# A change to a kernel

A Trainium2 kernel in raw Bass. Each change is traced through the code before it is run; then its result is given, and at the end why.

## The inputs

The reference program's inputs, by name, type and shape:

~~~text
x: float32 [6250, 256]
src: int32 [106250]
dst: int32 [106250]
L0_gnn_W_layer: float32 [256, 256]
L0_gnn_b_layer: float32 [256]
L0_gnn_w_a1: float32 [1, 256]
L0_gnn_b_a1: float32 [1]
L0_gnn_w_a2: float32 [1, 256]
L0_gnn_b_a2: float32 [1]
L0_mix_W_qkv: float32 [256, 768]
L0_mix_b_qkv: float32 [768]
L0_mix_W_out: float32 [256, 256]
L0_mix_b_out: float32 [256]
L0_ffn_router_w: float32 [8, 256]
L0_ffn_w1: float32 [8, 682, 256]
L0_ffn_w2: float32 [8, 256, 682]
L0_ffn_w3: float32 [8, 682, 256]
~~~

## The kernel

This version passes the check below. Parts that the changes do not touch are left out, as marked.

~~~python
from contextlib import ExitStack
import concourse.bass as bass
from concourse import mybir
ALU = mybir.AluOpType
ACT = mybir.ActivationFunctionType
AX = mybir.AxisListType
F32 = mybir.dt.float32
I32 = mybir.dt.int32
BF16 = mybir.dt.bfloat16
P = 128
N = 6250
C = 256
E = 106250
NT = 49
LAST = N - 48 * P
NB = 7
SW = NB * P
# ... lines 18 to 24 left out
GT = 880
G = 4
NG = GT // G
RING = 8
# ... lines 29 to 31 left out
F = 682
# ... lines 33 to 36 left out
LATE = 2
# ... lines 38 to 42 left out
def build(nc, x, src, dst, w_h, w_hT, b_h, w_a, b_a, w_qkv, w_vT, b_qkv, w_out, b_out, b_cols, w_router, w13, w2, out):
    assert (E + NBK * 127) // P <= GT <= SW and ROWS6 < PAD0 and (2 * N + NE * 127) // P <= MT
    ctx = ExitStack()
    with ctx:
        def sem(name):
            return ctx.enter_context(nc.semaphore(name))
        psum_all = ctx.enter_context(nc.psum_tensor("psum", [P, 8 * 512], F32))
# ... lines 50 to 60 left out
        def take(region, width, dt=F32, parts=P):
            a = at[region]
            at[region] += width
            assert at[region] <= ends[region], (region, dict(at))
            v = arena[0:parts, a:a + width]
            return v if dt == F32 else v.bitcast(dt)
# ... lines 67 to 69 left out
        ident, ones, before, iota = take(4, P), take(4, P), take(4, P), take(4, P)
        zeros = take(4, 2 * TW)
        iota_i = take(4, P, I32)
        a12 = take(4, 2 * NT)
        shift = take(4, 1)
        valid = take(4, NT)
        small = take(4, 64)
# ... lines 77 to 79 left out
        zero_i = take(4, NE, I32)
        router = take(4, 2 * NE)
        token_i = take(4, NT, I32)
        spare_i, spare = take(4, 1, I32), take(4, 1)
# ... lines 84 to 89 stand in the diff
        sign_out = [r[:, h * SW // 2:(h + 1) * SW // 2].bitcast(BF16) for r in turn_r for h in range(2)]
        keys = take(1, SW, I32)
        bound = take(1, NBK)
        above = take(1, NBK + 1)
# ... lines 94 to 101 left out
        pad_step = take(1, 1)
        hist = take(1, NT)
        scan = take(1, 2 * (64 + NT))
# ... lines 105 to 111 stand in the diff
        wcat = take(2, 2 * WW)
        wnat = take(2, 2 * C)
        wa_sb = take(2, 4)
# ... lines 115 to 117 left out
        ones_b = take(2, P // 2, BF16)
        at_p = at[2]
        psum = [psum_all[:, i * 512:(i + 1) * 512] for i in range(8)]
# ... lines 121 to 125 left out
        for j in range(3):
            n = len(range(j, NT, 3))
            again[f"x2_out{j}"] = (f"h_out{j}", 16 * n)
# ... lines 129 to 132 left out
        for new, old_ in (("y_done", "h_done"), ("yo_ready", "h_taken"), ("gate_done", "qk_done"), ("mid_done", "vo_done"),
                          ("xs_turned", "q2_turned"), ("xst_ready", "q2t_ready"), ("up_done", "xn_turned"),
                          ("logits_done", "kn_ready"), ("xn2t_ready", "xnt_ready"), ("x2_ready", "base_ready")):
# ... lines 136 to 138 left out
        def S(name):
            name = again.get(name, (name, 0))[0]
            if name not in s:
                s[name] = sem(name)
            return s[name]
# ... lines 144 to 152 left out
        def phase(eng, k):
            eng.drain().then_inc(S("stage_done"), 1)
            eng.wait_ge(S("stage_done"), 5 * k)
# ... lines 156 to 170 left out
        lane_i = take(2, NT, I32)
# ... lines 172 to 180 left out
        a1_rows = take(2, P)
        a1t_at = at[4]
        a1t, same = take(4, GT), take(4, GT)
        bt_i = take(4, GT, I32)
        tile_f, tile_i = same, bt_i
        restart(2)
        acc = arena[:, R1:R1 + ACC_W]
        col_all = take(2, GT, I32)
        lane_all = take(2, GT, I32)
        lane_row = take(2, GT // 2, BF16)
        iota_b = take(2, P // 2, BF16)
        at[5], ends[5] = R3 + (NE - LATE) * 4 * F, R4
        rows_in = [take(2, G * TW) for _ in range(RING - 2)] + [take(5, G * TW) for _ in range(2)]
        hot = [take(5, G * P // 2, BF16) for _ in range(RING)]
# ... lines 195 to 203 left out
        alpha = [take(2, G) for _ in range(RING)]
# ... lines 205 to 249 left out
        tcmp = psum_all[:, 0:P * NE]
# ... lines 251 to 255 left out
            return t[j] if isinstance(j, int) else t[bass.ds(j, 1), :, :].rearrange("a p c -> (a p) c")
        block = ctx.enter_context(nc.Block())
        from_here = dict(at)
# ... lines 259 to 264 stand in the diff
        PIECES, BATCH = 5, 5
        SLOTS = PIECES * NT + 7
        LANE, GAP, EARLY = 10, 6, 2
        class Slots:
            def __init__(self, emit):
                self.emit, self.n = emit, 0
            def __call__(self, count):
                for _ in range(min(count, SLOTS - self.n)):
# ... lines 273 to 282 left out
        def first_sync(sp):
            sp.wait_ge(S("edges_cleared"), 1)
            for to, of in ((row_t, src), (col_t, dst)):
                sp.dma_start(to[:, 0:HEAD // P], of[0:HEAD].rearrange("(p t) -> p t", p=P)).then_inc(S("edges_in"), 16)
                sp.dma_start(to[0:ROWS6, HEAD // P:SW], of[HEAD:HEAD + ROWS6 * P].rearrange("(p t) -> p t", p=ROWS6))\
# ... lines 288 to 312 left out
            sp.dma_start(table_d[DUMMY:DUMMY + 1, :], zeros[0:1, 0:TW]).then_inc(S("cleared"), 16)
            sp.dma_start(out[NT * P:, :], zeros[:, 0:C]).then_inc(S("cleared"), 16)
            table_tiles = table_d[0:NT * P, :].rearrange("(t p) c -> t p c", p=P)
            sp.dma_start(xs_d[NE * REGION:NE * REGION + P, :], zeros[:, 0:TW]).then_inc(S("cleared"), 16)
            for i in range(NT):
                sp.wait_ge(S("h_taken"), i + 1)
                sp.dma_start(table_tiles[i], hb[i % 3][:, 0:TW]).then_inc(S(f"h_out{i % 3}"), 16)
                sp.wait_ge(S("base_ready"), i + 1)
# ... lines 321 to 323 left out
                sp.wait_ge(S("q2t_ready"), i + 1)
# ... lines 325 to 328 left out
            for j in range(3):
                n = len(range(j, NT, 3))
                sp.wait_ge(S(f"h_out{j}"), 16 * n)
                sp.wait_ge(S(f"base_out{j}"), 16 * n)
                sp.wait_ge(S(f"q2t_out{j}"), 16 * n)
            sp.wait_ge(S("cleared"), 16 * 3)
        def first_pool(pool):
            pool.iota(iota_i[:, :], pattern=[[1, P]], base=0, channel_multiplier=0)
            pool.iota(lane_ci[:, :], pattern=[[1, 1]], base=0, channel_multiplier=1)
            pool.memset(above[:, 0:1], float(SW))
            pool.memset(above[:, NBK:NBK + 1], float(2 * (SW * P - E) - SW * P) / P)
            pool.memset(spread[:, :], 0.0).then_inc(S("iota_ready"), 1)
            pool.iota(lane_i[:, :], pattern=[[P, NT]], base=0, channel_multiplier=1).then_inc(S("pool_lanes"), 1)
            pool.memset(ident[:, :], 0.0)
            pool.memset(before[:, :], 1.0).then_inc(S("pool_set"), 1)
            pool.wait_ge(S("pool_set"), 1)
            pool.affine_select(out=ident[:, :], in_=ident[:, :], compare_op=ALU.not_equal, fill=1.0, base=0,
# ... lines 346 to 357 left out
            for i in range(NT):
                pool.wait_ge(S("h_taken"), i + 1)
                pool.tensor_copy(a12[:, 2 * i:2 * i + 2], hb[i % 3][:, C + 1:C + 3]).then_inc(S("a12_ready"), 1)
        def first_tensor(pe):
            mm = nc.tensor.matmul
            wo = wout_sb.rearrange("p (k n) -> p k n", k=2)
            def fold():
                pe.wait_ge(S("weights_in"), 16 * 11)
                for c in range(2):
                    for j in range(2):
                        mm(psum[4][:, c * C:(c + 1) * C], wvt_sb[:, j * C + c * P:j * C + c * P + P], wo[:, j, :],
                           start=(j == 0), stop=(j == 1))
                for c in range(2):
                    for j in range(2):
                        mm(psum[5][:, 2 * c:2 * c + 2], wnat[:, j * C + c * P:j * C + c * P + P], wa_sb[:, 2 * j:2 * j + 2],
                           start=(j == 0), stop=(j == 1))
                for j in range(2):
                    mm(psum[6][:, 0:C], b_col[:, j:j + 1].to_broadcast([P, P]), wo[:, j, :], start=(j == 0), stop=(j == 1))
                for j in range(2):
                    last = mm(psum[7][:, 0:2], b_col[:, 2 + j:3 + j].to_broadcast([P, P]), wa_sb[:, 2 * j:2 * j + 2],
                              start=(j == 0), stop=(j == 1))
                last.then_inc(S("folded"), 1)
                mm(gram_ps, ident[:, :], zeros[:, 0:512], start=True, stop=False, skip_group_check=True)
                mm(ksum_ps, ident[:, :], zeros[:, 0:4], start=True, stop=False, skip_group_check=True)
            def piece(s):
                i = tile_at(s, 1)
                if i is not None:
                    pe.wait_ge(S("xn_ready"), i + 1)
                    if i > 0:
                        pe.wait_ge(S("xnt_ready"), i)
                    nc.tensor.transpose(xnt_ps[:, 0:P], xn[i % 4][:, 0:P], ident[:, :])
                    nc.tensor.transpose(xnt_ps[:, P:C], xn[i % 4][:, P:C], ident[:, :]).then_inc(S("xn_turned"), 1)
                i = tile_at(s, 11)
                if i is not None:
                    pe.wait_ge(S("kn_ready"), i + 1)
                    pe.wait_ge(S("kn2_ready"), i + 1)
                    for c in range(2):
                        mm(gram_ps[:, c * C:(c + 1) * C], xn[i % 4][:, c * P:(c + 1) * P], kn[i % 2][:, :],
                           start=False, stop=False, skip_group_check=True)
                    for c in range(2):
                        mm(ksum_ps[:, c:c + 1], kn[i % 2][:, c * P:(c + 1) * P], ones[:, 0:1],
                           start=False, stop=False, skip_group_check=True)
                    for c in range(2):
                        last = mm(ksum_ps[:, 2 + c:3 + c], kn2[i % 2][:, c * P:(c + 1) * P], ones[:, 0:1],
                                  start=False, stop=False, skip_group_check=True)
                    last.then_inc(S("gram_done"), 1)
                i = tile_at(s, 7)
                if i is not None:
                    pe.wait_ge(S("q2_ready"), i + 1)
                    pe.wait_ge(S("base_ready"), i + 1)
                    nc.tensor.transpose(q2t_ps[:, 0:P], q2[i % 2][:, 0:P], ident[:, :])
                    nc.tensor.transpose(q2t_ps[:, P:C], q2[i % 2][:, P:C], ident[:, :]).then_inc(S("q2_turned"), 1)
                i = tile_at(s, 3)
                if i is not None:
                    pe.wait_ge(S("xnt_ready"), i + 1)
                    if i > 0:
                        pe.wait_ge(S("k2_ready"), i)
                        pe.wait_ge(S("q2_ready"), i)
                    mm(qk_ps, ones_b[:, :], bias_parts[:, QK:QK + 2 * C], start=True, stop=False)
                    for c in range(2):
                        last = mm(qk_ps, xnt[i % 2][:, c * P:(c + 1) * P], wc[:, c, QK:QK + 2 * C], start=False, stop=(c == 1))
                    last.then_inc(S("qk_done"), 1)
                i = tile_at(s, 4)
                if i is not None:
                    if i > 0:
                        pe.wait_ge(S("h_taken"), i)
                    for c in range(2):
                        last = mm(h_ps[:, 0:HW], xnt[i % 2][:, c * P:(c + 1) * P], wc[:, c, H0:H0 + HW], start=(c == 0), stop=(c == 1))
                    last.then_inc(S("h_done"), 1)
                i = tile_at(s, 5)
                if i is not None:
                    if i > 0:
                        pe.wait_ge(S("base_ready"), i)
                        pe.wait_ge(S("q2t_ready"), i)
                    mm(vo_ps, ones_b[:, :], bias_parts[:, VO:VO + C], start=True, stop=False)
                    for c in range(2):
                        last = mm(vo_ps, xnt[i % 2][:, c * P:(c + 1) * P], wc[:, c, VO:VO + C], start=False, stop=(c == 1))
                    last.then_inc(S("vo_done"), 1)
            slots = Slots(piece)
            def turn_all(to, of, sem):
                for b in range(NB):
                    last = nc.tensor.transpose(to[:, b * P:(b + 1) * P], of[:, b * P:(b + 1) * P], ident[:, :])
# ... lines 440 to 447 left out
            slots(LANE)
            pe.wait_ge(S("spread_ready"), 1)
            mm(sums_ps[:, NT:NT + 1], spread[:, :], ones[:, 0:1], start=True, stop=True)
            mm(sums_ps[:, 0:NT], ones[:, :], spread[:, PAD0:PAD0 + NT], start=True, stop=True).then_inc(S("hist_sums"), 1)
# ... lines 452 to 465 stand in the diff
                if b > 4:
                    act.wait_ge(S("hist_ready"), b - 4)
                a(sign_out[b % 4], row_f[:, :], ACT.Sign, bias=bound[:, b:b + 1], accum_out=above[:, b:b + 1])\
# ... lines 469 to 474 left out
            def piece(s):
# ... lines 476 to 479 left out
                if i is not None:
                    act.wait_ge(S("norms_ready"), 2 * (i // BATCH) + 2)
                    if i > 3:
                        act.wait_ge(S("gram_done"), i - 3)
# ... lines 484 to 486 left out
                if i is not None:
# ... lines 488 to 490 left out
                    a(k2[i % 2][:, :], qk_ps[:, C:2 * C], ACT.Square, accum_out=k2s[:, i:i + 1]).then_inc(S("k2_ready"), 1)
                i = tile_at(s, 5)
                if i is not None:
# ... lines 494 to 497 left out
                    a(q2[i % 2][:, :], qk_ps[:, 0:C], ACT.Square, accum_out=q2s[:, i:i + 1]).then_inc(S("q2_ready"), 1)
                i = tile_at(s, 6)
                if i is not None:
                    act.wait_ge(S("q2_ready"), i + 1)
# ... lines 502 to 505 left out
                if i is not None:
# ... lines 507 to 509 left out
                    a(xnt[i % 2][:, :], xnt_ps, ACT.Copy).then_inc(S("xnt_ready"), 1)
                i = tile_at(s, 8)
                if i is not None:
# ... lines 513 to 515 left out
                    a(q2t[i % 3], q2t_ps, ACT.Copy).then_inc(S("q2t_ready"), 1)
                i = tile_at(s, 9)
                if i is not None:
                    act.wait_ge(S("kn_ready"), i + 1)
                    if i > 1:
                        act.wait_ge(S("gram_done"), i - 1)
                    a(kn2[i % 2][:, :], kn[i % 2][:, :], ACT.Square).then_inc(S("kn2_ready"), 1)
            slots = Slots(piece)
# ... lines 524 to 530 left out
            for j in range(LANE):
                slots(1)
# ... lines 533 to 537 left out
            for k in range(8, 18):
                D = 1 << (k - 8)
                R = turn_r[0]
                slots(EARLY)
                act.wait_ge(S("rows_turned"), 2 * (k - 8) + 1)
                if D < P:
                    a(halves(R[:, 0:512], D, 1), halves(rows_ps[:, 0:512], D, 1), ACT.Copy)
                elif D == P:
                    a(halves(R[:, 0:512], D, 1), halves(rows_ps[:, 0:512], D, 1), ACT.Copy)
                elif D == 2 * P:
                    a(R[:, 256:512], rows_ps[:, 256:512], ACT.Copy)
                else:
                    a(R[:, 384:512], rows_ps[:, 384:512], ACT.Copy)
                act.wait_ge(S("rows_turned"), 2 * (k - 8) + 2)
                if D < P:
                    last = a(halves(R[:, 512:SW], D, 1), halves(rows_ps[:, 512:SW], D, 1), ACT.Copy)
                elif D == P:
                    last = a(R[:, 640:SW], rows_ps[:, 640:SW], ACT.Copy)
                elif D == 2 * P:
                    last = a(R[:, 640:SW], rows_ps[:, 640:SW], ACT.Copy)
                else:
                    last = a(R[:, 512:SW], rows_ps[:, 512:SW], ACT.Copy)
                last.then_inc(S("rows_lifted"), 1)
                slots(GAP - EARLY + k - 7)
                T = turn_t[0]
                slots(EARLY)
                act.wait_ge(S("cols_turned"), 2 * (k - 8) + 1)
                a(halves(T[:, 0:512], 64, 1), halves(cols_ps[:, 0:512], 64, 1), ACT.Copy)
                act.wait_ge(S("cols_turned"), 2 * (k - 8) + 2)
# ... lines 567 to 572 stand in the diff
                dve.wait_ge(S(f"x_in{i % XR}"), 16 * (i // XR) + 16)
                if i > 0:
                    dve.wait_ge(S("stats_done"), i)
                v.bn_stats(st6[i % 2][:, :], x_in[i % XR][:, :]).then_inc(S("ln_steps"), 1)
# ... lines 577 to 585 left out
            def fold():
# ... lines 587 to 589 left out
                v.tensor_scalar(valid[:, :], lane_i[:, :], float(N), None, ALU.is_lt)
                for c in range(2):
                    v.tensor_reduce(mean_w[:, 2 * c:2 * c + 2], wc[:, c, QK:QK + 2 * C].rearrange("p (m n) -> p m n", m=2), AX.X, ALU.add)
                o(v.tensor_reduce(mean_w[:, 4:6], bias[:, QK:QK + 2 * C].rearrange("p (m n) -> p m n", m=2), AX.X, ALU.add))
# ... lines 594 to 624 left out
            def piece(s):
                i = tile_at(s, 5)
                if i is not None:
# ... lines 628 to 630 left out
                    if i > 2:
                        dve.wait_ge(S(f"h_out{i % 3}"), 16 * (i // 3))
                        dve.wait_ge(S("a12_ready"), i - 2)
                    v.tensor_tensor(hb[i % 3][:, :], h_ps[:, 0:HW], bias[:, H0:H0 + HW], ALU.add).then_inc(S("h_taken"), 1)
                i = tile_at(s, 6)
                if i is not None:
# ... lines 637 to 639 left out
                    v.tensor_tensor(base[i % 3], vo_ps, x_in[i % XR][:, :], ALU.add).then_inc(S("base_ready"), 1)
                i = tile_at(s, 7)
                if i is not None:
                    dve.wait_ge(S("k2_ready"), i + 1)
# ... lines 644 to 650 left out
                if i is not None:
                    dve.wait_ge(S("k_steps"), k_steps(i + 1))
                    if i > 1:
                        dve.wait_ge(S("gram_done"), i - 1)
# ... lines 655 to 662 left out
            slots = Slots(piece)
            v.memset(row_t[:, HEAD // P:SW], LAST_KEY - 63 * P)
            v.memset(col_t[:, HEAD // P:SW], DUMMY).then_inc(S("edges_cleared"), 1)
            v.memset(ones[:, :], 1.0).then_inc(S("ones_ready"), 1)
# ... lines 667 to 672 left out
            v.tensor_scalar(bound[:, :], iota[:, 0:NBK], -float(P), 0.5, ALU.mult, ALU.add)
            for j in range(7):
                last = v.tensor_scalar(bits_i[:, j:j + 1], lane_ci[:, :], j, 1, ALU.logical_shift_right, ALU.bitwise_and)
# ... lines 676 to 684 left out
            o(v.tensor_scalar(pad_step[:, :], lane_c[:, :], 256.0, float(P - 256 * PAD0 - LAST_KEY), ALU.mult, ALU.add))
# ... lines 686 to 689 left out
            o(v.tensor_scalar(pad_on[:, 0:1], bits[:, 0:1], float(1 - P), float(P - 1), ALU.mult, ALU.add))
# ... lines 691 to 694 left out
            o(v.tensor_scalar(key_t[:, :], row_t[:, :], 0x1f80, None, ALU.bitwise_and))
            dve.wait_ge(S("v_steps"), o.n)
            o(v.scalar_tensor_tensor(key_t[:, :], key_t[:, :], float(KEY_BASE), row_t[:, :], ALU.add, ALU.add))
            dve.wait_ge(S("v_steps"), o.n)
            o(v.tensor_scalar(key_t[:, :], key_t[:, :], 13, None, ALU.logical_shift_left))
            dve.wait_ge(S("v_steps"), o.n)
            o(v.tensor_tensor(key_t[:, :], key_t[:, :], col_t[:, :], ALU.bitwise_or))
            dve.wait_ge(S("v_steps"), o.n)
            def firsts():
                o(v.tensor_scalar(tiles_i[:, :], sums[:, 0:NT], float(P - 1), None, ALU.add))
                dve.wait_ge(S("v_steps"), o.n)
                o(v.tensor_scalar(tiles_i[:, :], tiles_i[:, :], 7, None, ALU.logical_shift_right))
# ... lines 707 to 716 left out
                v.tensor_copy(first[:, NT:2 * NT], scan[:, side * W + 64:side * W + W])
                v.tensor_tensor(first[:, 0:NT], scan[:, side * W + 64:side * W + W], tiles_i[:, :], ALU.subtract)\
                    .then_inc(S("first_ready"), 1)
                dve.wait_ge(S("first_ready"), 1)
            def negate(ap, by=-1.0):
                return v.tensor_scalar(ap, ap, by, None, ALU.mult)
            def exchange(to, of, lo, hi, pieces):
                v.tensor_tensor(lo(to), lo(of), hi(of), ALU.min)
                o(v.tensor_tensor(hi(to), lo(of), hi(of), ALU.max))
                slots(pieces)
                dve.wait_ge(S("v_steps"), o.n)
            def lift(to, ps, lo, hi, pieces):
                v.tensor_tensor(lo(to), lo(ps), hi(to), ALU.min)
                o(v.tensor_tensor(hi(to), lo(ps), hi(to), ALU.max))
                slots(pieces)
# ... lines 732 to 737 stand in the diff
            turn, done = 0, 0
            for k in range(1, 8):
                for j in range(k - 1, -1, -1):
# ... lines 741 to 751 left out
                elif k == 6:
# ... lines 753 to 765 left out
            o(v.tensor_scalar(pad_n[:, :], pad_n[:, :], P - 1, None, ALU.bitwise_and))
            dve.wait_ge(S("v_steps"), o.n)
            o(v.tensor_scalar(pad_n[:, :], pad_n[:, :], -1.0, float(P), ALU.mult, ALU.add))
            dve.wait_ge(S("v_steps"), o.n)
            o(v.tensor_scalar(pad_n[:, :], pad_n[:, :], P - 1, None, ALU.bitwise_and))
# ... lines 771 to 773 left out
            o(v.tensor_scalar(pad_on[:, :], pad_seq[:, :], pad_count[:, :], pad_step[:, :], ALU.is_lt, ALU.mult))
            dve.wait_ge(S("v_steps"), o.n)
            o(v.tensor_scalar(pad_key[:, :], pad_on[:, :], float(LAST_KEY + KEY_BASE), None, ALU.add))
# ... lines 777 to 779 left out
            o(v.tensor_scalar(cur[PAD0:P, HEAD // P:SW], pad_key[PAD0:P, :].bitcast(F32), flip[PAD0:P, 6:7], None, ALU.mult))
# ... lines 781 to 784 left out
            for k in range(8, 18):
                D = 1 << (k - 8)
                to = turn_r[0]
# ... lines 788 to 794 stand in the diff
                elif D == 2 * P:
                    lift(to, rows_ps, lambda x: x[:, 512:640], lambda x: x[:, 768:896], 0)
                    lift(to, rows_ps, lambda x: x[:, 0:256], lambda x: x[:, 256:512], 1)
# ... lines 798 to 800 left out
                while D > 1:
# ... lines 802 to 805 left out
                    elif D == P:
# ... lines 807 to 809 left out
                        o(v.tensor_copy(to[:, 640:768], of[:, 640:768]))
                        exchange(to, of, lambda x: x[:, 512:640], lambda x: x[:, 768:896], 0)
                        exchange(to, of, lambda x: x[:, 0:256], lambda x: x[:, 256:512], 1)
# ... lines 813 to 822 stand in the diff
                if k < 13:
                    o(negate(of, flip[:, k - 7:k - 6]))
                elif k == 13:
                    o(negate(blocks[:, 0:NB:2, :], last_sign[:, 0:1]))
                    o(negate(blocks[:, 1:NB:2, :], last_sign[:, 1:2]))
                elif k == 14:
                    o(negate(of[:, 0:P]))
                    o(negate(of[:, 3 * P:5 * P]))
                elif k == 15:
                    o(negate(of[:, 2 * P:6 * P]))
                elif k == 16:
# ... lines 834 to 850 stand in the diff
                              start=(cx == 0), stop=(cx == 1))
            last.then_inc(S("kw_done"), 1)
        def mix_vector(dve, o):
            v = nc.vector
            dve.wait_ge(S("gram_done"), NT)
# ... lines 856 to 874 left out
            dve.wait_ge(S("kw_done"), 1)
# ... lines 876 to 880 left out
            for ck in range(2):
                last = v.tensor_scalar(kw_sb[:, ck * C:(ck + 1) * C], kw_sb[:, ck * C:(ck + 1) * C], kscale[:, ck:ck + 1],
                                       float(N) ** -0.5, ALU.mult, ALU.mult)
            last.then_inc(S("kw_ready"), 1)
# ... lines 885 to 942 stand in the diff
                        t = i * G + q
                        pool.indirect_dma_start(rows_in[j][:, q * TW:(q + 1) * TW], None, table_d[:, :],
                                                bass.IndirectOffsetOnAxis(ap=col_all[:, t:t + 1], axis=0))\
                            .then_inc(S(f"rows_in{j}"), 16)
            steady(pool, step, 0)
        def gather_tensor(pe):
            mm = nc.tensor.matmul
            def step(i, j, k):
                if live(i, 2):
# ... lines 952 to 956 left out
                    for q in range(G):
                        last = mm(psum[2 + b][:, 2 * q:2 * q + 2], member[b][:, q * P:(q + 1) * P], lb[b][:, q:q + G + 2:G + 1],
                                  start=True, stop=True)
                    last.then_inc(S("edge_done"), 1)
                if live(i, 4):
                    b, g, t = j % 2, (j - 4) % RING, i - 4
                    for q in range(G):
# ... lines 964 to 966 left out
                        mm(psum[4 + q][:, 0:C + 1], weight[b][:, q * P:(q + 1) * P], rows_in[g][:, q * TW:q * TW + C + 1],
                           start=True, stop=True).then_inc(S("product_done"), 1)
                if live(i, 0):
# ... lines 970 to 972 left out
                    for q in range(G):
                        pe.wait_ge(S("masked_ready"), i * G + q + 1)
                        last = nc.tensor.transpose(psum[b][:, q * P:(q + 1) * P], masked[b][:, q * P:(q + 1) * P], ident[:, :])
                    last.then_inc(S("masked_turned"), 1)
            steady(pe, step, 4)
        def gather_scalar(act):
            a = nc.scalar.activation
            act.wait_ge(S("cols_ready"), 1)
            act.wait_ge(S("lanes_ready"), 1)
            a(acc.rearrange("p (a c) -> p a c", c=TW), zeros[:, 0:TW].unsqueeze(1).to_broadcast([P, NT, TW]), ACT.Copy)\
                .then_inc(S("acc_cleared"), 1)
            def step(i, j, k):
                if live(i, 0):
# ... lines 986 to 988 left out
                    for q in range(G):
                        a(masked[j % 2][:, q * P:(q + 1) * P], hot[j][:, q * P:(q + 1) * P], ACT.Copy,
                          scale=a2s[j % 2][:, q:q + 1]).then_inc(S("masked_ready"), 1)
                if live(i, 3):
# ... lines 993 to 1000 left out
                    for q in range(G):
                        a(weight[b][:, q * P:(q + 1) * P], hot[(j - 3) % RING][:, q * P:(q + 1) * P], ACT.Copy,
                          scale=wexp[b][:, q:q + 1]).then_inc(S("weight_ready"), 1)
                if live(i, 1):
# ... lines 1005 to 1010 left out
                    if due((i - RING) * G):
                        act.wait_ge(S("acc_done"), (i - RING) * G)
                    a(alpha[(j - 1) % RING][:, :], dm[:, :], ACT.Exp).then_inc(S("alpha_ready"), 1)
# ... lines 1014 to 1022 stand in the diff
            dve.wait_ge(S("lanes_ready"), 1)
            v.tensor_copy(lane_row[:, :], lane_all[:, :]).then_inc(S("lane_rows_ready"), 1)
            dve.wait_ge(S("lane_rows_ready"), 1)
            def exponents(i, j, part):
# ... lines 1027 to 1030 left out
                if part == 0:
                    gv = rows_in[(j - 3) % RING].rearrange("p (q c) -> p q c", c=TW)
# ... lines 1033 to 1036 left out
                elif part == 1:
# ... lines 1038 to 1042 left out
            def add(i, j, q, columns):
# ... lines 1044 to 1054 left out
                v.scalar_tensor_tensor(here, here, alpha[(j - 5) % RING][:, q:q + 1], psum[4 + q][:, 0:C + 1],
                                       ALU.mult, ALU.add).then_inc(S("acc_done"), 1)
            def step(i, j, k):
                columns = None
                if live(i, 0):
# ... lines 1060 to 1064 left out
                    v.tensor_scalar(a2s[b][:, :], gv[:, :, C + 1], shift[:, :], 0.5, ALU.add, ALU.max)
                    if due((i - RING + 1) * G):
                        dve.wait_ge(S("weight_ready"), (i - RING + 1) * G)
# ... lines 1068 to 1071 left out
                if live(i, 5):
                    _, columns = nc.values_load_multi_w_load_instructions(
                        bt_i[0:1, ds((i - 5) * G, G)], engines=(dve.engine,), min_val=0, max_val=(NT - 1) * TW,
                        skip_runtime_bounds_check_because="the table holds first columns of buckets")
                add(i, j, 0, columns)
                exponents(i, j, 0)
                if live(i, 1):
# ... lines 1079 to 1081 left out
                    v.tensor_copy(lb[b][:, 0:G], a1t[:, ds(t * G, G)])
                add(i, j, 1, columns)
                exponents(i, j, 1)
                if live(i, 1):
# ... lines 1086 to 1088 left out
                    v.tensor_reduce(tile_max[:, :], psum[b].rearrange("p (q r) -> p q r", q=G)[:, :, :], AX.X, ALU.max)\
# ... lines 1090 to 1092 left out
                if live(i, 1):
# ... lines 1094 to 1096 left out
                    v.tensor_tensor_scan(nb[b][:, :], same[:, ds(t * G, G)], tile_max[:, :], nb[1 - b][:, G - 1:G],
# ... lines 1098 to 1104 left out
                    v.scalar_tensor_tensor(lin[:, :], nb[b][:, :], shift[:, :], a1t[:, ds(t * G, G)],
                                           ALU.subtract, ALU.add).then_inc(S("lin_steps"), 1)
                add(i, j, 3, columns)
                if live(i, 1):
# ... lines 1109 to 1119 left out
                    v.tensor_tensor(dm[:, :], dm0[:, :], same[:, ds(t * G, G)], ALU.mult).then_inc(S("dm_ready"), 1)
# ... lines 1121 to 1138 left out
        def route_sync(sp):
# ... lines 1140 to 1155 left out
            for i in range(NT):
# ... lines 1157 to 1162 left out
                if r == 4 and q < 4:
                    width = LATE * 4 * F // 4
                    part = slice((NE - LATE) * 4 * F + q * width, (NE - LATE) * 4 * F + (q + 1) * width)
                    sp.dma_start(w13_sb[:, part], w13[:, part]).then_inc(S("w13_in"), 16)
# ... lines 1167 to 1179 left out
        def route_tensor(pe):
            mm = nc.tensor.matmul
# ... lines 1182 to 1191 left out
            def turn(t):
# ... lines 1193 to 1197 left out
                nc.tensor.transpose(psum[2 + t % 2][:, P:C], row[:, P:C], ident[:, :]).then_inc(S("xn2_turned"), 1)
# ... lines 1199 to 1207 left out
            def offsets(b):
# ... lines 1209 to 1212 left out
                mm(psum[6][:, 0:NE], before[:, :], lane_count[:, :], start=(b == 0), stop=True).then_inc(S("offsets_done"), 1)
# ... lines 1214 to 1224 left out
            mm(psum[7][:, 0:NE], ones[:, :], running[(NB2 - 1) % 2][:, :], start=True, stop=True).then_inc(S("totals_done"), 1)
        def route_scalar(act):
            a = nc.scalar.activation
            for i in range(NT + RB + 7):
                if 0 <= i - 4 < NT:
# ... lines 1230 to 1233 left out
                    a(xn2t[t % 2][:, :], psum[2 + t % 2][:, 0:C], ACT.Copy).then_inc(S("xn2t_ready"), 1)
# ... lines 1235 to 1409 left out
        def experts_tensor(pe):
            mm = nc.tensor.matmul
            pe.wait_ge(S("w2_in"), after("w2_in", 16 * NE))
            def turn(i):
# ... lines 1414 to 1417 left out
                nc.tensor.transpose(psum[7][:, P:C], xs[i % 2][:, P:C], ident[:, :]).then_inc(S("xs_turned"), 1)
# ... lines 1419 to 1462 left out
        def experts_scalar(act):
            a = nc.scalar.activation
            for b in range(2):
                a(gg[b][:, 5 * P:6 * P], zeros[:, 0:P], ACT.Copy).then_inc(S("gg_cleared"), 1)
            act.wait_ge(S("xs_turned"), after("xs_turned", 1))
            a(xst[0][:, :], psum[7][:, 0:C], ACT.Copy).then_inc(S("xst_ready"), 1)
            def weighted(i):
# ... lines 1470 to 1473 left out
                a(yo[i % 2][:, :], psum[6][:, 0:C], ACT.Copy, scale=slot_gate[i % 2][:, :]).then_inc(S("yo_ready"), 1)
            for i in range(MT):
# ... lines 1476 to 1484 left out
                a(up_end[i % 2][0:FL, :], mid_ps[P // 2:P // 2 + FL, P:2 * P], ACT.Copy).then_inc(S("mid_sig"), 1)
                if i + 1 < MT:
# ... lines 1487 to 1489 left out
                    a(xst[1 - i % 2][:, :], psum[7][:, 0:C], ACT.Copy).then_inc(S("xst_ready"), 1)
# ... lines 1491 to 1546 left out
        def _(sp):
            first_sync(sp)
            phase(sp, 1)
            route_sync(sp)
            phase(sp, 3)
            experts_sync(sp)
# ... lines 1553 to 1559 stand in the diff
            phase(pool, 3)
            experts_pool(pool)
        @block.vector
        def _(dve):
# ... lines 1564 to 1567 left out
            phase(dve, 1)
            gather_vector(dve)
            phase(dve, 2)
            route_vector(dve, o)
            phase(dve, 3)
            experts_vector(dve)
# ... lines 1574 to 1581 stand in the diff
            route_tensor(pe)
            phase(pe, 3)
            experts_tensor(pe)
        @block.scalar
        def _(act):
            first_scalar(act)
            mix_scalar(act)
            phase(act, 1)
            gather_scalar(act)
            phase(act, 2)
            route_scalar(act)
            phase(act, 3)
# ... lines 1594 to 1630 left out
~~~

## The check

Each version is built for the chip and then run in the instruction-level simulator with its race detector on. The run must end, and the outputs must be finite and agree with the reference within bounds. A version can fail by a data race, a semaphore race, a deadlock, NaN or inf, wrong values, a read of memory that it has not written, or a refusal by the build. The simulator fills memory that was never written with NaN and refuses most reads of bytes that still belong to an earlier tile. The race detector takes semaphore waits and drains, with what follows from them, as order. Queue order serves between TensorE's matmuls and transposes, except in the row-tile case below; on another engine it does not order a compute instruction's write after an earlier compute instruction's read, whatever the distance. It also counts as data races, when nothing orders them, two engines on one PSUM bank and 32-partition quadrant, reads included; two matmuls from different row tiles of one tiling mode into one bank and quadrant; and two Pool instructions in which different Q7 cores both read or both write the same 16 partitions, the cores being counted from each operand's start partition. A wait on an engine's compute instruction covers its earlier compute instructions. Most reads of SBUF or PSUM bytes last written under another tensor's name are refused, padding included.

## Change 1, to the kernel above

~~~diff
--- before.py
+++ after.py
@@ -84,6 +84,7 @@
         ohb, prod = arena[:, R1:R1 + GT], arena[:, R1 + GT:R1 + 2 * GT]
         row_t, col_t = take(1, SW, I32), take(1, SW, I32)
         key_t = take(1, SW, I32)
+        same_b, ohb_b = key_t[:, 0:GT // 2].bitcast(BF16), key_t[:, GT // 2:GT].bitcast(BF16)
         row_f = take(1, SW)
         turn_t = [take(1, SW) for _ in range(2)]
         turn_r = [take(1, SW) for _ in range(2)]
@@ -105,7 +106,7 @@
         tiles_i = take(1, NT, I32)
         first = take(1, 2 * NT)
         edge = take(1, 2)
-        bweight = take(1, 1)
+        bweight = take(1, 1, BF16)[:, 0:1]
         at[2] = at[1]
         QK, VO, H0, ONE, A0 = 0, 2 * C, 3 * C, 4 * C, 4 * C + 1
         WW, HW = 4 * C + 3, C + 3
@@ -259,6 +260,7 @@
         rows_ps = cols_ps = psum_all[:, 0:SW]
         sums_ps = psum_all[:, SW:SW + NT + 1]
         qk_ps, h_ps, vo_ps, q2t_ps, xnt_ps = psum[4], psum[5], psum[6][:, 0:C], psum[6][:, C:2 * C], psum[7][:, 0:C]
+        edge_ps = psum_all[0:NT, SW + NT + 1:SW + NT + 3]
         gram_ps, ksum_ps = psum[2], psum[3][:, 0:4]
         def halves(ap, d, h):
             return ap.rearrange("p (g h d) -> p g h d", h=2, d=d)[:, :, h, :]
@@ -452,14 +454,39 @@
             first_turn = (7 * 8 // 2 - 1) % 2
             for k in range(8, 18):
                 pe.wait_ge(S("to_rows"), k - 7)
+                if k == 9:
+                    pe.wait_ge(S("first_ready"), 1)
+                    for c in range(2):
+                        mm(edge_ps[:, c:c + 1], first[:, c * NT:(c + 1) * NT], ident[:, 0:1], start=True, stop=True)
                 turn_all(rows_ps, turn_t[first_turn if k == 8 else 0], "rows_turned")
                 slots(GAP + k - 7)
                 pe.wait_ge(S("to_cols"), k - 7)
                 turn_all(cols_ps, turn_r[(k - 8) % 2], "cols_turned")
                 slots(GAP + 7)
+            slots(SLOTS)
+            tables_early(pe)
             pe.wait_ge(S("to_rows"), 11)
             turn_all(rows_ps, turn_t[0], "rows_turned")
-            slots(SLOTS)
+        def tables_early(pe):
+            mm = nc.tensor.matmul
+            H = GT // 2
+            pe.wait_ge(S("a12_ready"), NT)
+            pe.wait_ge(S("k2_ready"), NT)
+            pe.wait_ge(S("q2_ready"), NT)
+            nc.tensor.transpose(psum[4][0:NT, 0:P], a12.rearrange("p (t c) -> p t c", c=2)[:, :, 1], ident[:, :])\
+                .then_inc(S("turned"), 1)
+            pe.wait_ge(S("tables_ready"), 1)
+            pe.wait_ge(S("h_taken"), NT)
+            pe.wait_ge(S("base_ready"), NT)
+            pe.wait_ge(S("q2t_ready"), NT)
+            for h in range(2):
+                last = mm(psum[5 + h][:, 0:H], ones_b[0:NT, :], same_b[0:NT, h * H:(h + 1) * H], start=True, stop=True)
+            last.then_inc(S("same_done"), 1)
+            pe.wait_ge(S("a2_least"), 1)
+            pe.wait_ge(S("xnt_ready"), NT)
+            nc.tensor.transpose(psum[7][0:1, 0:P], small[:, 0:1], ident[:, :]).then_inc(S("least_turned"), 1)
+            pe.wait_ge(S("a1_ready"), 1)
+            mm(psum[4][:, 0:H], a1_rows[0:NT, :], ohb[0:NT, 0:H], start=True, stop=True).then_inc(S("a1t_done"), 1)
         def first_scalar(act):
             a = nc.scalar.activation
             def bucket(b):
@@ -567,6 +594,15 @@
                 a(halves(T[:, 512:SW], 64, 1), halves(cols_ps[:, 512:SW], 64, 1), ACT.Copy).then_inc(S("cols_lifted"), 1)
                 slots(GAP - EARLY + 7)
             slots(SLOTS)
+            H = GT // 2
+            act.wait_ge(S("turned"), 1)
+            a(a1_rows[0:NT, :], psum[4][0:NT, 0:P], ACT.Copy).then_inc(S("a1_ready"), 1)
+            act.wait_ge(S("same_done"), 1)
+            for h in range(2):
+                last = a(same[:, h * H:(h + 1) * H], psum[5 + h][:, 0:H], ACT.Copy)
+            last.then_inc(S("same_ready"), 1)
+            act.wait_ge(S("a1t_done"), 1)
+            a(a1t[:, 0:H], psum[4][:, 0:H], ACT.Copy).then_inc(S("a1t_ready"), 1)
         def first_vector(dve, o):
             v = nc.vector
             def stats(i):
@@ -732,6 +768,18 @@
                 dve.wait_ge(S("v_steps"), o.n)
             def parts(d):
                 return (lambda x: halves(x, d, 0)), (lambda x: halves(x, d, 1))
+            def buckets(part):
+                if part == 0:
+                    o(v.tensor_copy(tile_f[:, :], tile_i[:, :]))
+                    o(v.tensor_scalar(bweight[:, :], lane_i[:, 0:1], -1.0, float(NT - 1), ALU.mult, ALU.add))
+                elif part == 1:
+                    o(v.tensor_scalar(prod[0:NT, :], tile_f[0:NT, :], edge[0:NT, 1:2], None, ALU.is_lt))
+                elif part == 2:
+                    o(v.scalar_tensor_tensor(ohb[0:NT, :], tile_f[0:NT, :], edge[0:NT, 0:1], prod[0:NT, :], ALU.is_ge, ALU.mult))
+                else:
+                    v.memset(same_b[0:NT, 0:1], 0.0)
+                    v.tensor_copy(ohb_b[0:NT, :], ohb[0:NT, :])
+                    v.tensor_tensor(same_b[0:NT, 1:GT], ohb[0:NT, 1:GT], ohb[0:NT, 0:GT - 1], ALU.mult).then_inc(S("tables_ready"), 1)
             cur = key_t.bitcast(F32)
             o(negate(cur.rearrange("p (g c) -> p g c", c=4)[:, :, 0:2]))
             dve.wait_ge(S("v_steps"), o.n)
@@ -788,7 +836,12 @@
                 if k == 8:
                     firsts()
                 slots(GAP)
+                if k in (10, 11):
+                    buckets(2 * (k - 10))
                 dve.wait_ge(S("rows_lifted"), k - 7)
+                if k == 9:
+                    dve.wait_ge(S("rows_turned"), 4)
+                    o(v.tensor_copy(edge[0:NT, :], edge_ps))
                 if D <= P:
                     w = SW if D < P else 6 * P
                     lift(to[:, 0:w], rows_ps[:, 0:w], *parts(D), 1)
@@ -813,10 +866,19 @@
                     of, turn = to, 1 - turn
                 dve.sem_inc(S("to_cols"), 1)
                 slots(GAP)
+                if k in (10, 11):
+                    buckets(2 * (k - 10) + 1)
                 dve.wait_ge(S("cols_lifted"), k - 7)
                 of, turn = turn_t[0], 1
                 lift(of, cols_ps, *parts(64), 1)
                 for j in range(5, -1, -1):
+                    if k == 17 and j == 4:
+                        dve.wait_ge(S("a12_ready"), NT)
+                        v.tensor_reduce(small[:, 0:1], a12.rearrange("p (t c) -> p t c", c=2)[:, :, 0], AX.X, ALU.min)\
+                            .then_inc(S("a2_least"), 1)
+                    if k == 17 and j == 0:
+                        dve.wait_ge(S("least_turned"), 1)
+                        o(v.tensor_reduce(small[0:1, 1:2], psum[7][0:1, 0:P], AX.X, ALU.min))
                     exchange(turn_t[turn], of, *parts(1 << j), 1)
                     of, turn = turn_t[turn], 1 - turn
                 blocks = of.rearrange("p (b c) -> p b c", c=P)
@@ -834,17 +896,27 @@
                     o(negate(of[:, 0:4 * P]))
                 dve.wait_ge(S("v_steps"), o.n)
                 dve.sem_inc(S("to_rows"), 1)
+            slots(SLOTS)
+            v.tensor_scalar(small[0:1, 2:3], small[0:1, 1:2], -1.0, 1.0, ALU.mult, ALU.add).then_inc(S("least_ready"), 1)
+            dve.wait_ge(S("gram_done"), NT)
+            dve.wait_ge(S("same_done"), 1)
             dve.wait_ge(S("rows_turned"), 2 * 11)
             o(v.tensor_copy(keys.bitcast(F32), rows_ps))
-            slots(SLOTS)
+            dve.wait_ge(S("v_steps"), o.n)
+            v.tensor_scalar(col_all[:, :], keys[:, 0:GT], 8191, None, ALU.bitwise_and).then_inc(S("cols_ready"), 1)
+            v.tensor_scalar(lane_all[:, :], keys[:, 0:GT], 13, 255, ALU.logical_shift_right, ALU.bitwise_and)\
+                .then_inc(S("lanes_ready"), 1)
         def mix_scalar(act):
             act.wait_ge(S("gt_copied"), 1)
             nc.scalar.activation(kscale[:, :], ksum_ps[:, 2:4], ACT.Sqrt)
             act.wait_ge(S("q4_ready"), NT)
             nc.scalar.activation(fac2[:, :], q4s[:, :], ACT.Sqrt).then_inc(S("roots_ready"), 1)
+            act.wait_ge(S("a1t_done"), 2)
+            nc.scalar.activation(a1t[:, GT // 2:GT], psum[7][:, 0:GT // 2], ACT.Copy).then_inc(S("a1t_ready"), 1)
         def mix_tensor(pe):
             mm = nc.tensor.matmul
             pe.wait_ge(S("gt_copied"), 1)
+            pe.wait_ge(S("a1t_ready"), 1)
             for ck in range(2):
                 for cx in range(2):
                     last = mm(psum[4][:, ck * C:(ck + 1) * C], gt_sb[:, cx * C + ck * P:cx * C + ck * P + P], wc[:, cx, VO:VO + C],
@@ -885,58 +957,36 @@
         def tables_tensor(pe):
             mm = nc.tensor.matmul
             H = GT // 2
-            pe.wait_ge(S("kw_ready"), 1)
-            pe.wait_ge(S("a12_ready"), NT)
-            nc.tensor.transpose(psum[0][0:NT, 0:P], first[:, 0:NT], ident[:, :])
-            nc.tensor.transpose(psum[0][0:NT, P:2 * P], first[:, NT:2 * NT], ident[:, :])
-            nc.tensor.transpose(psum[0][0:NT, 2 * P:3 * P], a12.rearrange("p (t c) -> p t c", c=2)[:, :, 1], ident[:, :])\
-                .then_inc(S("turned"), 1)
-            pe.wait_ge(S("a2_least"), 1)
-            nc.tensor.transpose(psum[7][0:1, 0:P], small[:, 0:1], ident[:, :]).then_inc(S("least_turned"), 1)
-            pe.wait_ge(S("tables_ready"), 1)
+            pe.wait_ge(S("least_ready"), 1)
+            mm(psum[7][:, H:H + 1], ones[0:1, :], small[0:1, 2:3], start=True, stop=True)
+            mm(psum[7][:, 0:H], a1_rows[0:NT, :], ohb[0:NT, H:GT], start=True, stop=True).then_inc(S("a1t_done"), 1)
+            pe.wait_ge(S("same_ready"), 1)
             for h in range(2):
-                mm(psum[1 + h][:, 0:H], ones[0:NT, :], prod[0:NT, h * H:(h + 1) * H], start=True, stop=True)
-                mm(psum[3 + h][:, 0:H], a1_rows[0:NT, :], ohb[0:NT, h * H:(h + 1) * H], start=True, stop=True)
-                mm(psum[5 + h][0:1, 0:H], bweight[0:NT, :], ohb[0:NT, h * H:(h + 1) * H], start=True, stop=True)
-            mm(psum[0][:, 0:1], ones[0:1, :], small[0:1, 2:3], start=True, stop=True).then_inc(S("tables_done"), 1)
+                last = mm(psum[5 + h][0:1, 0:H], bweight[0:NT, :], ohb_b[0:NT, h * H:(h + 1) * H], start=True, stop=True)
+            last.then_inc(S("tables_done"), 1)
         def tables_vector(dve, o):
             v = nc.vector
             H = GT // 2
-            o(v.tensor_copy(tile_f[:, :], tile_i[:, :]))
-            o(v.tensor_scalar(bweight[:, :], lane_i[:, 0:1], -1.0, float(NT - 1), ALU.mult, ALU.add))
-            dve.wait_ge(S("a12_ready"), NT)
-            v.tensor_reduce(small[:, 0:1], a12.rearrange("p (t c) -> p t c", c=2)[:, :, 0], AX.X, ALU.min)\
-                .then_inc(S("a2_least"), 1)
-            dve.wait_ge(S("turned"), 1)
-            v.tensor_copy(edge[0:NT, 0:1], psum[0][0:NT, 0:1])
-            v.tensor_copy(edge[0:NT, 1:2], psum[0][0:NT, P:P + 1])
-            o(v.tensor_copy(a1_rows[0:NT, :], psum[0][0:NT, 2 * P:3 * P]))
-            dve.wait_ge(S("v_steps"), o.n)
-            o(v.tensor_scalar(prod[0:NT, :], tile_f[0:NT, :], edge[0:NT, 1:2], None, ALU.is_lt))
-            dve.wait_ge(S("v_steps"), o.n)
-            o(v.scalar_tensor_tensor(ohb[0:NT, :], tile_f[0:NT, :], edge[0:NT, 0:1], prod[0:NT, :], ALU.is_ge, ALU.mult))
-            dve.wait_ge(S("least_turned"), 1)
-            o(v.tensor_reduce(small[0:1, 1:2], psum[7][0:1, 0:P], AX.X, ALU.min))
-            dve.wait_ge(S("v_steps"), o.n)
-            v.memset(prod[0:NT, 0:1], 0.0)
-            v.tensor_tensor(prod[0:NT, 1:GT], ohb[0:NT, 1:GT], ohb[0:NT, 0:GT - 1], ALU.mult)
-            v.tensor_scalar(small[0:1, 2:3], small[0:1, 1:2], -1.0, 1.0, ALU.mult, ALU.add).then_inc(S("tables_ready"), 1)
             dve.wait_ge(S("tables_done"), 1)
             for h in range(2):
-                v.tensor_copy(same[:, h * H:(h + 1) * H], psum[1 + h][:, 0:H])
-                v.tensor_copy(a1t[:, h * H:(h + 1) * H], psum[3 + h][:, 0:H])
                 v.tensor_scalar(bt_i[0:1, h * H:(h + 1) * H], psum[5 + h][0:1, 0:H], -float(TW), float((NT - 1) * TW),
                                 ALU.mult, ALU.add)
-            v.tensor_copy(shift[:, :], psum[0][:, 0:1])
+            dve.wait_ge(S("a1t_done"), 2)
+            v.tensor_copy(shift[:, :], psum[7][:, H:H + 1])
         def steady(eng, step, lag):
             for i in range(NG + lag):
                 step(i, i % RING, i // RING)
         def live(i, lag, n=NG):
             return not isinstance(i, int) or 0 <= i - lag < n
         def gather_pool(pool):
+            for j in range(3):
+                pool.wait_ge(S(f"h_out{j}"), 16 * len(range(j, NT, 3)))
+            pool.wait_ge(S("cleared"), 16 * 3)
             pool.wait_ge(S("cols_ready"), 1)
             def step(i, j, k):
                 if live(i, 0):
+                    if i == RING - 3:
+                        pool.wait_ge(S("kw_done"), 1)
                     if due((i - RING + 1) * G):
                         pool.wait_ge(S("product_done"), (i - RING + 1) * G)
                     for q in range(G):
@@ -1014,9 +1064,6 @@
             steady(act, step, 3)
         def gather_vector(dve):
             v = nc.vector
-            v.tensor_scalar(col_all[:, :], keys[:, 0:GT], 8191, None, ALU.bitwise_and).then_inc(S("cols_ready"), 1)
-            v.tensor_scalar(lane_all[:, :], keys[:, 0:GT], 13, 255, ALU.logical_shift_right, ALU.bitwise_and)\
-                .then_inc(S("lanes_ready"), 1)
             v.memset(nb[1][:, :], 0.0)
             v.memset(lb[1][:, :], 0.0)
             v.tensor_copy(iota_b[:, :], iota[:, :])
@@ -1553,7 +1600,7 @@
         @block.gpsimd
         def _(pool):
             first_pool(pool)
-            phase(pool, 1)
+            pool.drain().then_inc(S("stage_done"), 1)
             gather_pool(pool)
             phase(pool, 2)
             dispatch_pool(pool)
@@ -1574,8 +1621,8 @@
         @block.tensor
         def _(pe):
             first_tensor(pe)
+            tables_tensor(pe)
             mix_tensor(pe)
-            tables_tensor(pe)
             phase(pe, 1)
             gather_tensor(pe)
             phase(pe, 2)
~~~

### Trace

1. Hunks in order.
 - `same_b`, `ohb_b`: bf16 views over `key_t`. `bweight` becomes bf16.
 - `edge_ps`: columns 946 and 947, bank 1, partitions 0 to 48.
 - `first_tensor`: two matmuls into `edge_ps` at k=9, all slots, then `tables_early` (banks 4 to 7; `turned`, `same_done`, `least_turned`, `a1t_done`), then the last turn.
 - `first_scalar` tail: copies to `a1_rows`, `same` and half of `a1t` (`a1_ready`, `same_ready`, `a1t_ready`).
 - `first_vector`: `buckets(0..3)` at k=10 and 11, `edge` copy at k=9, minima at k=17. The tail writes `keys`, `col_all`, `lane_all`.
 - `mix_scalar`: waits `a1t_done` 2 and copies the second half of `a1t` from bank 7. `mix_tensor` waits `a1t_ready` 1.
 - `tables_tensor` and `tables_vector` shrink. PE runs tables before mix.
 - `gather_pool`: new waits on `h_out`, `cleared`, `kw_done`. Pool drains and does not wait for phase 1. `gather_vector` loses the key decoding.

2. Views over `key_t`: 440 fp32 columns hold 880 bf16, so the two views take columns 0 to 879 of 896. Are the keys still needed at k=11? From k=8 the sort reads `turn_t` and `turn_r`, as `turn_all(rows_ps, turn_t[...])` shows. `ohb` and `prod` start at R1, and where region 1 begins is not printed. If it begins at R1, they span R1 to R1+1759 and lie over `row_t` and `col_t`, dead once `key_t` is built.

3. `edge_ps` at k=9. The output is `first.T @ ident[:, 0:1]`, that is row 0 of `first`, one value per partition, the same number that the old transposes gave in column 0. PE waits `to_rows` 2, which dve raises after `cols_lifted` 1 and its own lift, so nobody reads bank 1 then. `first_ready` 1 comes from `firsts()` at k=8. The turn writes columns 0 to 895 only and clears bits, not data. The dve read waits `rows_lifted` 2 and `rows_turned` 4, which cover the act reads and the PE writes. PE next writes bank 1 after `to_cols`, raised after later `v_steps` waits. This access holds.

4. `buckets` chain: part 0 at k=10 before the row lift, part 1 after `to_cols`, part 2 at k=11, part 3 after that. Between each pair an exchange waits `v_steps` at `o.n`, so `tile_f`, `edge`, `prod` and `ohb` are complete before being read. Who orders `tile_i`? Its writer is in lines left out. All operands are SBUF and legal for VectorE. Part 3 ends with `tables_ready`, and a wait on it covers `same_b` and `ohb_b`.

5. Could dve hang at k=17? It waits `a12_ready` 49 at j=4, which needs its own `h_taken` 49, slot 240+5=245, so 246 slots issued. Per k the PE issues (GAP+k-7)+(GAP+7) = k+12, sum 245 over k=8 to 17, and it starts with LANE 10. The printed dve pieces, 6+1+(k-8)+6+1+6, give the same sum if each exchange takes one. Before j=4 five remain, so 240 plus the earlier slots. Six earlier ones are enough. The pre-sort counts are left out, but PE and act both use ten. At j=0 dve waits `least_turned`; PE first finishes slot 251, needing `kn_ready` 49 and `kn2_ready` 49. The kn2 offset is 9, so kn sits near slot 248, and 244 plus ten covers it. No cycle shows.

6. `tables_early` banks. Bank 4 (`qk_ps`): `k2_ready` and `q2_ready` at NT, the same waits that guard the next tile's write. Bank 5 (`h_ps`): `h_taken` NT. Bank 6: `base_ready` and `q2t_ready` NT. Bank 7 (`xnt_ps`): `xnt_ready` NT. The bank 4 rewrite waits `a1_ready`, after act's read. Each write has its wait. `same` is also `tile_f`; act writes it after `same_done`, which follows `tables_ready`, so dve's reads are over.

7. `mix_tensor` overwrites bank 4 after `a1t_ready` 1. Act raises it to 1 after the first-half copy; the second increment is later on act. That wait closes the bank.

8. Bank 7 in `tables_tensor`. After `least_ready` (raised after dve read `psum[7][0:1, 0:P]`), PE writes column H=440 and then columns 0 to 439, and raises `a1t_done` to 2. Two readers follow:
 - act, in `mix_scalar`: `act.wait_ge(S("a1t_done"), 2)`, then `activation(a1t[:, GT // 2:GT], psum[7][:, 0:GT // 2], ...)`, then `a1t_ready` 2.
 - dve, in `tables_vector`: `dve.wait_ge(S("a1t_done"), 2)`, then `v.tensor_copy(shift[:, :], psum[7][:, H:H + 1])`.
 Both are reads of one 2 KiB bank on all four quadrants; 441 fp32 columns fit in bank 7. Is there an order between them?

9. Order from act to dve: a dve wait on `a1t_ready` 2 or on something after it. `tables_vector` is printed whole and waits only `tables_done` and `a1t_done`. `tables_done` comes from PE, whose waits before it are `least_ready` and `same_ready`; act raises `same_ready` in `first_scalar`, before this copy. `kw_done` follows `a1t_ready` 1 only. `roots_ready` is raised by the Sqrt before the copy. Parts of `mix_vector` are left out but unchanged, and no printed line there waits on the new count.

10. Order from dve to act: act's copy waits `a1t_done` 2, which PE reaches after `least_ready`, raised before the shift read. Nothing act waits on follows the shift copy. The phase drain comes after both. So the two reads are unordered. The Trainium skill (PSUM page) says ScalarE reading against VectorE reading on one bank and quadrant raises the collision even at disjoint columns. The check counts it.

11. Remaining places. The early Pool drain raises `stage_done` once; Pool's second increment needs `product_done` from after phase 1, so the count of 5 stays sound. Gathers 0 to 4 start after `cols_ready`, with `h_out` and `cleared` making `table_d` complete. Whether `rows_in` 0 to 4 lie over buffers that `base_out` or `q2t_out` still read depends on layout lines left out. `bt_i` reads of banks 5 and 6 follow `tables_done`, and PE wrote them after `same_ready`.

12. Weighing: the sort-side moves close line by line, and values look unchanged. The ScalarE and VectorE reads of bank 7, both released by `a1t_done` 2, have no order on any printed path, which does not depend on timing. A slot shortage that would hang dve is only possible. The forecast is a data race of the PSUM bank kind.

Verdict before the run: it fails with a data race (chance of passing: 9 in 100).

### Result

The version failed with a data race.

~~~text
PsumBankConflict: PSUM bank conflict (core 0): DVE READ(psum) and the earlier Activation READ(psum) both use PSUM bank 7, partitions 0-31, and nothing orders them: the earlier instruction is Activation instruction #448 and engine DVE is only synchronized with Activation instructions through #447.
Prior Instruction I-47200 : ACT Activation wait:S[a1t_done]>=2 out=[dt.float32@arena_set+49650:[[52900, 128], [1, 440]]] in=[dt.float32@psum_set+3584:[[4096, 128], [1, 440]], 0, 1, 0] func=ActivationFunctionType.Copy  update:S[a1t_ready]++1
Current Instruction I-7472 : DVE TensorCopy wait:S[a1t_done]>=2 out=[dt.float32@arena_set+48008:[[52900, 128], [1, 1]]] in=[dt.float32@psum_set+4024:[[4096, 128], [1, 1]]] 
~~~

## Trying a fix

Steps 8 to 10 found this fault. I-47200 is the `a1t` copy in `mix_scalar`, Activation #448; I-7472 is the `shift` copy, synchronized only through #447. Both start on `a1t_done` 2 in bank 7. The DVE read needs Activation's `a1t_ready` 2.

~~~diff
--- before.py
+++ after.py
@@ -972,5 +972,5 @@
                 v.tensor_scalar(bt_i[0:1, h * H:(h + 1) * H], psum[5 + h][0:1, 0:H], -float(TW), float((NT - 1) * TW),
                                 ALU.mult, ALU.add)
-            dve.wait_ge(S("a1t_done"), 2)
+            dve.wait_ge(S("a1t_ready"), 2)
             v.tensor_copy(shift[:, :], psum[7][:, H:H + 1])
         def steady(eng, step, lag):
~~~

`a1t_ready` reaches 2 only when the ScalarE copy is complete, and that copy itself waited `a1t_done` 2, so the new wait covers both the reader and the PE writes. Act needs `gt_copied`, `q4_ready` and `a1t_done` 2, none of which follows the shift copy, so a cycle is unlikely. No column is added. The main risk is a second race hidden in the left-out layout, such as `rows_in` or `col_all` over buffers still read. Chance of passing: 82 in 100.

The patched version passed the check.

The run confirms that the new wait orders the two reads of bank 7 and that the check finds no second fault behind it; the patched version was not run on a chip. That `gt_copied` and `q4_ready` do not follow the shift copy rested on the order of the vector block's calls, which stands in left-out lines; the passing run shows that no cycle arises. The patch cures the fault. It gives up the overlap of the `shift` copy with ScalarE's copy of the second half of `a1t`, and keeps the rest of the change. No printed line shows the same slip elsewhere.

## Why change 1 failed

The rule that decides is in the check and on the PSUM page of the Trainium skill: ScalarE and VectorE reads of one bank and quadrant collide when nothing orders them, even at disjoint columns. The page adds error 1004 and readers that mostly get wrong data. A chip is harmed when the reads overlap in time.

Before the change, VectorE alone copied `same`, `a1t`, `bt_i` and `shift` out of PSUM, so no second engine read those results.

The trace in hindsight. Steps 8 to 10 decided the case and hold. Recounted: 441 columns fit a bank of 512; PE issues k+12 slots for each k, 245 in all; VectorE issues the same if each stage of exchanges takes one slot, as the printed ones do (a stage split in two passes 0 and 1), so 240 before j=4 at k=17.

Step 5's hang doubt is settled by the patched version, as is step 11's doubt about `rows_in` 0 to 4, in the simulator only. Step 2's region start, the writer of `tile_i` in step 4, step 5's pre-sort slots and the place of `kn`, step 9's view of `mix_vector`, and step 10's claim that nothing act waits on follows the shift copy rested on left-out lines. The race message bears out steps 9 and 10. The slot shortage was ranked only as possible.

To carry over. When PSUM evacuation that one engine did is split between ScalarE and VectorE, list every reader of each bank and quadrant and check that waits, direct or through other engines, put one engine's read after the other's completion; a shared wait on the matmul does not order the two reads, even at disjoint columns.
